# A change to a kernel

A Trainium2 kernel in raw Bass. Each change is traced through the code before it is run; then its result is given, and at the end why.

## The inputs

The reference program's inputs, by name, type and shape:

~~~text
x: float32 [128, 64, 256]
adj: float32 [64, 64]
L0_gnn_W1: float32 [512, 256]
L0_gnn_b1: float32 [512]
L0_gnn_g1: float32 [512]
L0_gnn_be1: float32 [512]
L0_gnn_W2: float32 [256, 512]
L0_gnn_b2: float32 [256]
L0_gnn_g2: float32 [256]
L0_gnn_be2: float32 [256]
L1_gnn_Wc: float32 [256, 256]
L1_gnn_bc: float32 [256]
L1_gnn_g1: float32 [256]
L1_gnn_be1: float32 [256]
L1_gnn_Wq: float32 [256, 256]
L1_gnn_Wk: float32 [256, 256]
L1_gnn_Wv: float32 [256, 256]
L1_gnn_Wo: float32 [256, 256]
L1_gnn_bo: float32 [256]
L1_gnn_g2: float32 [256]
L1_gnn_be2: float32 [256]
L1_gnn_W1: float32 [256, 512]
L1_gnn_b1: float32 [512]
L1_gnn_W2: float32 [512, 256]
L1_gnn_b2: float32 [256]
L1_gnn_g3: float32 [256]
L1_gnn_be3: float32 [256]
L2_gnn_Wg0: float32 [256, 256]
L2_gnn_bg0: float32 [256]
L2_gnn_Wg1: float32 [256, 256]
L2_gnn_bg1: float32 [256]
L2_gnn_Wih: float32 [4, 1024, 256]
L2_gnn_Whh: float32 [4, 1024, 256]
L2_gnn_bih: float32 [4, 1024]
L2_gnn_bhh: float32 [4, 1024]
L3_gnn_W: float32 [256, 256]
L3_gnn_a: float32 [512, 1]
~~~

## The kernel

This version passes the check below. Parts that the changes do not touch are left out, as marked.

~~~python
from contextlib import ExitStack
import concourse.bass as bass
from concourse import mybir
F32 = mybir.dt.float32
F16 = mybir.dt.float16
ALU = mybir.AluOpType
ACT = mybir.ActivationFunctionType
AX = mybir.AxisListType
P = 128
BATCH, NODES, DIM = 128, 64, 256
HID = 2 * DIM
HEADS = 4
# ... lines 13 to 15 left out
KT = DIM // P
HT = HID // P
TILE = 512
BLK = TILE // P
TILE_BATCHES = TILE // NODES
TILES = BATCH * NODES // TILE
STREAMS = 2
ROUNDS = TILES // STREAMS
BANKS = 4
EPS = 1e-5
WSCALE = 256.0
UNSCALE = 1.0 / WSCALE
# ... lines 28 to 34 left out
UNIT = 1024
def weight_places():
    at, place = 0, {}
# ... lines 38 to 44 left out
COLS = [("b1", HT), ("g1", HT), ("be1", HT), ("b2", KT), ("g2", KT), ("be2", KT), ("l1_b1", HT),
        ("bih", SKIPS * GATES // P), ("bhh", SKIPS * GATES // P), ("a", 2 * KT)]
ROWS = ["bc", "g1", "be1", "bo", "g2", "be2", "b2", "g3", "be3", "bg0", "bg1"]
def col_places():
    at, place = 0, {}
    for name, n in COLS:
        place[name] = (at, n)
# ... lines 52 to 57 stand in the diff
GATE_I, GATE_F, GATE_G, GATE_O = range(4)
NORMS = 7
LN_L0, LN_G1, LN_G2, LN_G3, LN_L1, LN_L2, LN_L3 = range(NORMS)
def cell_width(c):
    p = CELLS[c][0]
    return TILE // 2 if p == 1 else TILE_BATCHES * (NODES // p)
def cell_tokens(buf, c):
    p, step, first = CELLS[c]
    if first is not None:
        return buf[:, :, first:first + TILE // 2]
    windows = NODES // p
    return buf.rearrange("q k (b t) -> q k b t", t=NODES)[:, :, :, step:step + (windows - 1) * p + 1:p]
def like_cell(ap, c):
    p, _, first = CELLS[c]
    return ap if first is not None else ap.rearrange("q k (b w) -> q k b w", b=TILE_BATCHES)
def is_last_step(c):
    return CELLS[c][1] == CELLS[c][0] - 1
def build(nc, x, adj, adj_t, wpack, w3t, cols, rows, out):
    ctx = ExitStack()
    with ctx:
        def sb(name, shape, dt=F32):
            return ctx.enter_context(nc.sbuf_tensor(name, shape, dt))
        def sem(name):
            return ctx.enter_context(nc.semaphore(name))
# ... lines 82 to 101 left out
        xa = [sb(f"xa_{s}", [P, BLK, DIM]) for s in range(STREAMS)]
        t = [sb(f"t_{s}", [P, BLK, DIM]) for s in range(STREAMS)]
        x1 = [sb(f"x1_{s}", [P, BLK, DIM]) for s in range(STREAMS)]
        xb = [sb(f"xb_{s}", [P, BLK, DIM]) for s in range(STREAMS)]
        hl_a = [sb(f"hl_a_{s}", [P, 2, KT, TILE], F16) for s in range(STREAMS)]
        hl_b = [sb(f"hl_b_{s}", [P, 2, KT, TILE], F16) for s in range(STREAMS)]
        pool_mem = [sb(f"pool_mem_{s}", [P, 5 * KT * TILE]) for s in range(STREAMS)]
        stats = [sb(f"stats_{s}", [P, BLK, 6]) for s in range(STREAMS)]
        mv = [sb(f"mv_{s}", [P, BLK, 2]) for s in range(STREAMS)]
        ve = [sb(f"ve_{s}", [P, BLK]) for s in range(STREAMS)]
# ... lines 112 to 118 stand in the diff
        bnst1 = sb("bnst1", [P, HT, TILES, 6])
        bnst2 = sb("bnst2", [P, KT, TILES, 6])
        ps = [ctx.enter_context(nc.psum_tensor(f"ps_{s}", [P, BANKS, 512], F32)) for s in range(STREAMS)]
        h_dram = nc.dram_tensor("h_scratch", [TILES, P, HT, TILE], F32, kind="Internal").ap()
        o_dram = nc.dram_tensor("o_scratch", [TILES, P, KT, TILE], F32, kind="Internal").ap()
        x_tiles = x.rearrange("(r s b2 b) n d -> r s (b n) b2 d", r=ROUNDS, s=STREAMS, b=P // NODES)
        out_tiles = out.rearrange("(r s b2 b) n d -> r s (b n) b2 d", r=ROUNDS, s=STREAMS, b=P // NODES)
        h_tiles = h_dram.rearrange("(r s) p m n -> r s p m n", s=STREAMS)
        o_tiles = o_dram.rearrange("(r s) p m n -> r s p m n", s=STREAMS)
        def weight(name, k, c0, n):
            at, width = W_AT[name]
            a = at + k * width + c0
            return w_hi[:, a:a + n], w_lo[:, a:a + n]
# ... lines 132 to 138 left out
        def product(o, l, r, first, last):
            nc.tensor.matmul(o, l[0], r[0], start=first, stop=False, skip_group_check=True)
            nc.tensor.matmul(o, l[0], r[1], start=False, stop=False, skip_group_check=True)
            return nc.tensor.matmul(o, l[1], r[0], start=False, stop=last, skip_group_check=True)
        def zeros_like(ap):
            z = zero[:, 0:1]
            while len(z.shape) < len(ap.shape):
                z = z.unsqueeze(1)
            return z.broadcast_to(list(ap.shape))
# ... lines 148 to 152 left out
        with ExitStack() as pctx:
# ... lines 154 to 189 left out
            WA = ps[1][:, 0, 0:2 * KT]
# ... lines 191 to 333 left out
                def store(s, n):
                    sp.wait_ge(hid_out[s], n * HT + 1)
                    sp.dma_start(h_tiles[bass.ds(n - 1, 1), s].rearrange("o p m n -> (o p) m n"), hid[s])\
                        .then_inc(hid_stored[s], 16)
# ... lines 338 to 422 left out
                nc.vector.tensor_tensor(bn1[:, 0, :], vecs("g1"), small[:, 24:24 + HT], ALU.mult).then_inc(bn_step, 1)
# ... lines 424 to 432 left out
        with ExitStack() as pctx:
            def psems(name):
                return [pctx.enter_context(nc.semaphore(f"{name}_{s}")) for s in range(STREAMS)]
# ... lines 436 to 446 left out
                def store(s, n):
                    sp.wait_ge(o_out[s], n * KT + 1)
                    sp.dma_start(o_tiles[bass.ds(n - 1, 1), s].rearrange("o p m n -> (o p) m n"), act_in[s][:, :, :])\
                        .then_inc(o_stored[s], 16)
# ... lines 451 to 486 left out
                def high(s, n):
                    pool.wait_ge(o_ps[s], n)
                    for m in range(HT):
                        pool.wait_ge(rel[s], n * HT - (HT - 1 - m))
                        nc.gpsimd.tensor_tensor(hl[s][m // KT][:, 0, m % KT, :], hid[s][:, m, :],
                                                zero[:, 0:1].broadcast_to([P, TILE]), ALU.add).then_inc(rel_hi[s], 1)
# ... lines 493 to 499 left out
            def _(dve):
# ... lines 501 to 504 left out
                def low(s, n):
                    for m in range(HT):
                        dve.wait_ge(rel_hi[s], n * HT - (HT - 1 - m))
                        nc.vector.tensor_tensor(hl[s][m // KT][:, 1, m % KT, :], hid[s][:, m, :],
                                                hl[s][m // KT][:, 0, m % KT, :], ALU.subtract).then_inc(rel_lo[s], 1)
# ... lines 510 to 529 left out
                nc.vector.tensor_tensor(bn2[:, 0, :], vecs("g2"), small[:, 24:24 + KT], ALU.mult).then_inc(bn_step, 1)
                dve.wait_ge(bn_step, KT + 2)
                nc.vector.tensor_tensor(small[:, 32:32 + KT], m_v[:, :, 0], bn2[:, 0, :], ALU.mult).then_inc(bn_step, 1)
# ... lines 533 to 535 left out
            def _(pe):
                def second(s, n):
                    pe.wait_ge(o_out[s], n * KT - KT + 1)
                    for k in range(HT):
                        pe.wait_ge(rel_lo[s], n * HT - (HT - 1 - k))
                        half = hl[s][k // KT]
                        for m in range(KT):
                            mm = product(ps[s][:, m, :], weight("l0_w2", k, m * P, P),
                                         (half[:, 0, k % KT, :], half[:, 1, k % KT, :]), k == 0, k == HT - 1)
                    mm.then_inc(o_ps[s], 1)
# ... lines 546 to 548 left out
        with ExitStack() as pctx:
            def psems(name):
                return [pctx.enter_context(nc.semaphore(f"{name}_{s}")) for s in range(STREAMS)]
            x_in, o_in, out_stored, banks_free = (psems(n) for n in ("x_in", "o_in", "out_stored", "banks_free"))
            y_ok, y_ps = psems("y_ok"), psems("y_ps")
# ... lines 554 to 557 left out
            scaled_ok, shifted_ok, pre_ok, x1_ok, x2_ok = (
                psems(n) for n in ("scaled_ok", "shifted_ok", "pre_ok", "x1_ok", "x2_ok"))
            q_ps, k_ps, v_ps, q_ok, k_ok, v_ok = (psems(n) for n in ("q_ps", "k_ps", "v_ps", "q_ok", "k_ok", "v_ok"))
# ... lines 561 to 563 left out
            gate_ps, gate_ok, ig_ok, fc_ok, c_ok, tanh_ok, h_ok, h_hi, h_lo = (
                psems(n) for n in ("gate_ps", "gate_ok", "ig_ok", "fc_ok", "c_ok", "tanh_ok", "h_ok", "h_hi", "h_lo"))
            hf_ps, wh_ps, wh_ok, s_ps, s1_ok, e_ok, lrelu_ok, emask_ok, enmax_ok, eexp_ok, einv_ok, att_ps, att_t, av_ps = (
                psems(n) for n in ("hf_ps", "wh_ps", "wh_ok", "s_ps", "s1_ok", "e_ok", "lrelu_ok", "emask_ok", "enmax_ok",
                                   "eexp_ok", "einv_ok", "att_ps", "att_t", "av_ps"))
            XP, X1T, OT, X2T, XBT, H0, H1, XCT = range(8)
            FEATS = 8
# ... lines 571 to 576 stand in the diff
                return n * each - (each - 1 - j)
            GATE_LIST = [[GATE_I, GATE_G, GATE_O] if CELLS[c][1] == 0 else [GATE_I, GATE_G, GATE_F, GATE_O]
                         for c in range(NCELL)]
            GATE_AT = [sum(len(g) for g in GATE_LIST[:c]) for c in range(NCELL)]
            NGATE = sum(len(g) for g in GATE_LIST)
            STEPPED = [c for c in range(NCELL) if CELLS[c][1] > 0]
# ... lines 583 to 596 left out
            gates = [m[:, 0:2048].rearrange("p (g n) -> p g n", g=4) for m in mem]
            cell_c = [m[:, 2048:2560] for m in mem]
            cell_t = [m[:, 2560:3072] for m in mem]
            cell_h = [m[:, 3072:3584] for m in mem]
            cell_hl = [m[:, 3584:4096].bitcast(F16).rearrange("p (c n) -> p c n", c=2) for m in mem]
            state = [m[:, 4096:5120].rearrange("p (k n) -> p k n", k=KT) for m in mem]
            state_hl = feat_dst[H1]
# ... lines 604 to 608 left out
            xc = x1
            block = pctx.enter_context(nc.Block())
            @block.sync
            def _(sp):
                def load_o(s, r):
                    sp.dma_start(act_in[s][:, :, :], o_tiles[bass.ds(r, 1), s].rearrange("o p m n -> (o p) m n"))\
                        .then_inc(o_in[s], 16)
                def load_x(s, r):
                    sp.dma_start(xa[s][:, :, :], x_tiles[bass.ds(r, 1), s].rearrange("o p b d -> (o p) b d"))\
                        .then_inc(x_in[s], 16)
                def store(s, n):
# ... lines 620 to 637 stand in the diff
                    sp.wait_ge(out_stored[s], 16 * ROUNDS + 1)
            @block.tensor
            def _(pe):
                def turn_y(s, n):
                    pe.wait_ge(banks_free[s], n)
                    pe.wait_ge(y_ok[s], n * KT)
                    for f in range(KT):
                        for b in range(BLK):
                            mm = nc.tensor.transpose(by_token(s, 0)[:, b, f * P:(f + 1) * P],
                                                     act_in[s][:, f, b * P:(b + 1) * P], ident[:, :])
                    mm.then_inc(y_ps[s], 1)
                def chebyshev(s, n):
                    pe.wait_ge(ln_out[s], at(n, NORMS, LN_L0))
                    for f in range(KT):
                        for b in range(BLK):
                            mm = nc.tensor.matmul(by_feature(s, feat_bank[XP])[:, f, b * P:(b + 1) * P],
                                                  xa[s][:, b, f * P:(f + 1) * P], cheb_t[:, :], start=True, stop=True)
                    mm.then_inc(feat_ps[s], 1)
                def dense(s, src, name, bank):
                    kts = src.shape[2]
                    for b in range(BLK):
                        for k in range(kts):
                            mm = product(by_token(s, bank)[:, b, :],
# ... lines 661 to 663 left out
                def conv(s, n):
                    pe.wait_ge(feat_lo[s], at(n, FEATS, XP))
                    dense(s, hl_a[s][:, :, :, :], "wc", 0).then_inc(hc_ps[s], 1)
                def turn(s, src, j):
                    for f in range(KT):
                        for b in range(BLK):
                            mm = nc.tensor.transpose(by_feature(s, feat_bank[j])[:, f, b * P:(b + 1) * P],
                                                     src[s][:, b, f * P:(f + 1) * P], ident[:, :])
                    mm.then_inc(feat_ps[s], 1)
# ... lines 673 to 689 stand in the diff
                        if b == 2:
                            pe.wait_ge(v_ok[s], n)
                        for h in range(HEADS):
                            d = slice(h % 2 * HEAD_DIM, h % 2 * HEAD_DIM + HEAD_DIM)
                            mm = nc.tensor.matmul(score(s, b, h), q[s][d, h // 2, b * P:(b + 1) * P],
                                                  kk[s][d, h // 2, b * P:(b + 1) * P], start=True, stop=True)
                            if b % 2 == 1 and h >= HEADS - 2:
                                mm.then_inc(score_ps[s], 1)
                def turn_probs(s, n):
                    for b in range(BLK):
# ... lines 700 to 702 left out
                        for h in range(HEADS):
                            mm = nc.tensor.transpose(ps[s][:, SCORE_BANK[b], h * P:(h + 1) * P], prob[s][:, b, h, :],
                                                     ident[:, :])
                        mm.then_inc(prob_ps[s], 1)
                def attend(s, n):
                    pe.wait_ge(prob_t[s], n * BLK)
                    for b in range(BLK):
                        for h in range(HEADS):
                            d = slice(h % 2 * HEAD_DIM, h % 2 * HEAD_DIM + HEAD_DIM)
                            mm = nc.tensor.matmul(ps[s][d, feat_bank[OT] + h // 2, b * P:(b + 1) * P],
                                                  vv[s][:, b, h * HEAD_DIM:(h + 1) * HEAD_DIM], prob_tr[s][:, b, h, :],
                                                  start=True, stop=True)
                    mm.then_inc(feat_ps[s], 1)
                def attn_out(s, n):
                    pe.wait_ge(feat_lo[s], at(n, FEATS, OT))
                    dense(s, hl_a[s][:, :, :, :], "wo", 2).then_inc(wo_ps[s], 1)
# ... lines 719 to 721 left out
                def mlp_up(s, n):
                    pe.wait_ge(feat_lo[s], at(n, FEATS, X2T))
# ... lines 724 to 735 left out
                def gcn_dense(s, n, j):
                    pe.wait_ge(feat_lo[s], at(n, FEATS, (XBT, H0)[j]))
                    dense(s, (hl_a, hl_b)[j][s][:, :, :, :], ("wg0", "wg1")[j], 2).then_inc(wg_ps[s], 1)
# ... lines 739 to 745 left out
                def cell(s, n, c):
# ... lines 747 to 764 left out
                    if step > 0:
                        pe.wait_ge(h_lo[s], at(n, NCELL, c - 1))
                        for j, g in enumerate(GATE_LIST[c]):
# ... lines 768 to 773 left out
                            mm.then_inc(gate_ps[s], 1)
                def turn_state(s, n):
                    pe.wait_ge(h_ok[s], n * NCELL)
                    pe.wait_ge(gate_ok[s], n * NGATE)
                    for f in range(KT):
                        for b in range(BLK):
                            mm = nc.tensor.transpose(by_token(s, 0)[:, b, f * P:(f + 1) * P],
                                                     state[s][:, f, b * P:(b + 1) * P], ident[:, :])
                    mm.then_inc(hf_ps[s], 1)
                def turn_xc(s, n):
                    pe.wait_ge(ln_out[s], at(n, NORMS, LN_L2))
                    turn(s, xc, XCT)
                def gat_dense(s, n):
                    pe.wait_ge(feat_lo[s], at(n, FEATS, XCT))
                    src = hl_b[s]
# ... lines 789 to 791 left out
                    for b in range(BLK):
                        for k in range(KT):
                            mm = product(ps[s][:, 3, b:b + 1],
                                         (src[:, 0, k, b * P:(b + 1) * P], src[:, 1, k, b * P:(b + 1) * P]),
                                         (wa1[:, 0, k:k + 1], wa1[:, 1, k:k + 1]), k == 0, k == KT - 1)
                    mm.then_inc(s_ps[s], 1)
                    dense(s, src[:, :, :, :], "w3", 0).then_inc(wh_ps[s], 1)
                def turn_att(s, n):
                    pe.wait_ge(eexp_ok[s], n)
                    for b in range(BLK):
                        mm = nc.tensor.transpose(ps[s][:, 2, b * P:(b + 1) * P], att[s][:, b, :], ident[:, :])
                    mm.then_inc(att_ps[s], 1)
                def gat_mix(s, n):
                    pe.wait_ge(wh_ok[s], n)
                    pe.wait_ge(att_t[s], n)
                    for b in range(BLK):
# ... lines 808 to 829 stand in the diff
                    act.wait_ge(o_in[s], n * 16)
                    for m in range(KT):
                        nc.scalar.activation(act_in[s][:, m, :], act_in[s][:, m, :], ACT.Identity,
                                             bias=bn2[:, 1, m:m + 1], scale=bn2[:, 0, m:m + 1]).then_inc(y_ok[s], 1)
                def ln_apply(s, n, j, dst):
                    act.wait_ge(ln_nmr[s], at(n, NORMS, j))
                    for b in range(BLK):
                        op = nc.scalar.activation(dst[s][:, b, :], t[s][:, b, :], ACT.Identity, bias=nmr[s][:, b:b + 1],
                                                  scale=rstd[s][:, b:b + 1])
                    op.then_inc(ln_out[s], 1)
                def high(s, n, j):
# ... lines 841 to 850 stand in the diff
                    for b in range(BLK):
                        act.wait_ge(nmax_ok[s], at(n, BLK, b))
                        for h in range(HEADS):
# ... lines 854 to 857 left out
                def take_probs(s, n):
                    for b in range(BLK):
                        act.wait_ge(prob_ps[s], at(n, BLK, b))
                        nc.scalar.copy(prob_tr[s][:, b, :, :], ps[s][:, SCORE_BANK[b], :]
                                       .rearrange("p (h n) -> p h n", h=HEADS)).then_inc(prob_t[s], 1)
                def gelus(s, n):
                    for m in range(HT):
                        act.wait_ge(w1_ps[s], at(n, HT, m))
                        nc.scalar.activation(gelu[s][:, m, :], ps[s][:, HID_BANK[m], :], ACT.Gelu, bias=vec("l1_b1", m),
                                             scale=UNSCALE).then_inc(gelu_ok[s], 1)
                def cell(s, n, c):
                    p = CELLS[c][0]
                    w = cell_width(c)
                    if c == 1:
                        act.wait_ge(h_ok[s], at(n, NCELL, 0))
                    for j, g in enumerate(GATE_LIST[c]):
                        act.wait_ge(gate_ps[s], gate_at(n, c, j))
                        for m in range(KT):
                            bias = ((p - 1) * 4 + g) * KT + m
                            op = nc.scalar.activation(gates[s][:, g, m * w:(m + 1) * w], ps[s][:, g, m * w:(m + 1) * w],
                                                      ACT.Tanh if g == GATE_G else ACT.Sigmoid,
                                                      bias=lstm_b[:, bias:bias + 1], scale=UNSCALE)
                        op.then_inc(gate_ok[s], 1)
                    act.wait_ge(c_ok[s], at(n, NCELL, c))
                    nc.scalar.activation(cell_t[s][:, 0:KT * w], cell_c[s][:, 0:KT * w], ACT.Tanh).then_inc(tanh_ok[s], 1)
                def take_wh(s, n):
                    act.wait_ge(wh_ps[s], n)
                    nc.scalar.activation(wh[s], by_token(s, 0), ACT.Copy, scale=UNSCALE).then_inc(wh_ok[s], 1)
                def gat_exps(s, n):
                    act.wait_ge(enmax_ok[s], n)
                    for b in range(BLK):
                        op = nc.scalar.activation(att[s][:, b, :], att[s][:, b, :], ACT.Exp, bias=smax[s][:, b:b + 1],
                                                  accum_out=ssum[s][:, b:b + 1])
                    op.then_inc(eexp_ok[s], 1)
# ... lines 892 to 926 stand in the diff
                    pool.wait_ge(ln_ve[s], at(n, NORMS, j))
                    nc.gpsimd.tensor_tensor(rstd[s][:, :], ve[s][:, :], nhalf[:, 0:BLK], ALU.pow).then_inc(ln_rstd[s], 1)
                def scale(s, n, j, name):
                    pool.wait_ge(ln_out[s], at(n, NORMS, j))
                    nc.gpsimd.tensor_tensor(t[s][:, :, :], t[s][:, :, :], row_of(name), ALU.mult).then_inc(scaled_ok[s], 1)
                def x1_bias(s, n):
                    pool.wait_ge(x1_ok[s], n)
                    pool.wait_ge(out_stored[s], n * 16 - 15)
                    nc.gpsimd.tensor_tensor(xb[s][:, :, :], x1[s][:, :, :], row_of("bo"), ALU.add).then_inc(pre_ok[s], 1)
                def probs(s, n):
                    for b in range(BLK):
                        pool.wait_ge(inv_ok[s], at(n, BLK, b))
                        nc.gpsimd.tensor_tensor(prob[s][:, b, :, :], prob[s][:, b, :, :],
                                                ssum[s][:, b * HEADS:(b + 1) * HEADS].unsqueeze(2)
                                                .broadcast_to([P, HEADS, P]), ALU.mult).then_inc(prob_ok[s], 1)
                def x2_bias(s, n):
                    pool.wait_ge(x2_ok[s], n)
                    nc.gpsimd.tensor_tensor(xb[s][:, :, :], x1[s][:, :, :], row_of("b2"), ALU.add).then_inc(pre_ok[s], 1)
                def gelu_high(s, n):
                    for m in range(HT):
                        pool.wait_ge(gelu_ok[s], at(n, HT, m))
                        nc.gpsimd.tensor_tensor(gelu_hl[s][:, 0, m, :], gelu[s][:, m, :],
                                                zero[:, 0:1].broadcast_to([P, TILE]), ALU.add)\
                            .then_inc(gelu_hi[s], 1)
                def xa_bias(s, n):
# ... lines 952 to 987 stand in the diff
                    nc.vector.memset(small[:, 42 + s:43 + s], 0.0).then_inc(banks_free[s], 1)
                    nc.vector.memset(small[:, 44 + s:45 + s], 0.0).then_inc(out_stored[s], 1)
                held = [0]
                def wait_apart(semaphore, value):
                    dve.wait_ge(semaphore, value)
                    nc.vector.memset(hold[:, held[0]:held[0] + 1], 0.0)
                    held[0] += 1
                def ln(s, n, j):
# ... lines 996 to 1004 left out
                    nc.vector.tensor_scalar(ve[s][:, :], mv[s][:, :, 1], EPS, None, ALU.add).then_inc(ln_ve[s], 1)
                def ln_shift(s, n, j):
                    dve.wait_ge(ln_rstd[s], at(n, NORMS, j))
                    nc.vector.scalar_tensor_tensor(nmr[s][:, :], mv[s][:, :, 0], -1.0, rstd[s][:, :], ALU.mult, ALU.mult)\
                        .then_inc(ln_nmr[s], 1)
                def add_y(s, n):
                    dve.wait_ge(x_in[s], n * 16)
                    dve.wait_ge(y_ps[s], n)
                    nc.vector.tensor_tensor(t[s][:, :, :], by_token(s, 0), xa[s][:, :, :], ALU.add).then_inc(t_ok[s], 1)
                    ln(s, n, LN_L0)
                def low(s, n, j):
# ... lines 1016 to 1018 left out
                    if j in feat_relu:
                        nc.vector.scalar_tensor_tensor(lo, src, 0.0, hi, ALU.max, ALU.subtract).then_inc(feat_lo[s], 1)
                    else:
                        nc.vector.tensor_tensor(lo, src, hi, ALU.subtract).then_inc(feat_lo[s], 1)
                def conv_bias(s, n):
                    dve.wait_ge(hc_ps[s], n)
                    nc.vector.scalar_tensor_tensor(t[s][:, :, :], by_token(s, 0), UNSCALE, row_of("bc"), ALU.mult, ALU.add)\
                        .then_inc(t_ok[s], 1)
                    ln(s, n, LN_G1)
# ... lines 1028 to 1033 left out
                def take_v(s, n):
                    dve.wait_ge(v_ps[s], n)
                    nc.vector.tensor_scalar(vv[s], by_token(s, 0), UNSCALE, None, ALU.mult).then_inc(v_ok[s], 1)
# ... lines 1037 to 1049 left out
                def invert_sums(s, n):
                    for b in range(BLK):
                        dve.wait_ge(exp_ok[s], at(n, BLK, b))
                        part = ssum[s][:, b * HEADS:(b + 1) * HEADS]
                        nc.vector.reciprocal(part, part).then_inc(inv_ok[s], 1)
# ... lines 1055 to 1060 left out
                def make_x2(s, n):
                    dve.wait_ge(scaled_ok[s], at(n, 3, 1))
                    nc.vector.tensor_tensor(x1[s][:, :, :], t[s][:, :, :], row_of("be2"), ALU.add).then_inc(x2_ok[s], 1)
                def gelu_low(s, n):
                    for m in range(HT):
                        dve.wait_ge(gelu_hi[s], at(n, HT, m))
                        nc.vector.tensor_tensor(gelu_hl[s][:, 1, m, :], gelu[s][:, m, :], gelu_hl[s][:, 0, m, :],
                                                ALU.subtract).then_inc(gelu_lo[s], 1)
                def add_mlp(s, n):
                    dve.wait_ge(pre_ok[s], at(n, 3, 1))
# ... lines 1071 to 1074 left out
                def add_xa(s, n):
                    dve.wait_ge(pre_ok[s], at(n, 3, 2))
                    dve.wait_ge(scaled_ok[s], at(n, 3, 2))
                    nc.vector.tensor_tensor(t[s][:, :, :], t[s][:, :, :], xb[s][:, :, :], ALU.add).then_inc(t_ok[s], 1)
                    ln(s, n, LN_L1)
                def gcn_bias(s, n, j):
                    dve.wait_ge(wg_ps[s], at(n, 2, j))
                    nc.vector.scalar_tensor_tensor(wg[s], by_token(s, 2), UNSCALE, row_of(("bg0", "bg1")[j]), ALU.mult,
                                                   ALU.add).then_inc(wg_ok[s], 1)
                def cell(s, n, c):
# ... lines 1085 to 1087 left out
                    if CELLS[c][1] == 0:
                        dve.wait_ge(gate_ok[s], gate_at(n, c, 1))
                        nc.vector.tensor_tensor(cc, g[GATE_I], g[GATE_G], ALU.mult).then_inc(c_ok[s], 1)
                    else:
                        i = STEPPED.index(c)
                        dve.wait_ge(gate_ok[s], gate_at(n, c, 1))
                        nc.vector.tensor_tensor(g[GATE_I], g[GATE_I], g[GATE_G], ALU.mult).then_inc(ig_ok[s], 1)
                        dve.wait_ge(gate_ok[s], gate_at(n, c, 2))
                        nc.vector.tensor_tensor(cc, cc, g[GATE_F], ALU.mult).then_inc(fc_ok[s], 1)
                        dve.wait_ge(fc_ok[s], at(n, len(STEPPED), i))
                        nc.vector.tensor_tensor(cc, cc, g[GATE_I], ALU.add).then_inc(c_ok[s], 1)
                    dve.wait_ge(tanh_ok[s], at(n, NCELL, c))
                    if is_last_step(c):
                        h, hi, lo = (cell_tokens(x, c) for x in
                                     (state[s], state_hl[s][:, 0, :, :], state_hl[s][:, 1, :, :]))
                        o, th = (like_cell(x.rearrange("q (k w) -> q k w", k=KT), c) for x in (g[GATE_O], tc))
                    else:
# ... lines 1105 to 1110 stand in the diff
                    dve.wait_ge(hf_ps[s], n)
                    nc.vector.tensor_tensor(t[s][:, :, :], by_token(s, 0), xb[s][:, :, :], ALU.add).then_inc(t_ok[s], 1)
                    ln(s, n, LN_L2)
                def gat_logits(s, n):
                    dve.wait_ge(s_ps[s], n)
                    nc.vector.tensor_scalar(s1[s], ps[s][:, 3, 0:BLK], UNSCALE, None, ALU.mult).then_inc(s1_ok[s], 1)
# ... lines 1117 to 1132 left out
                def gat_sums(s, n):
                    dve.wait_ge(eexp_ok[s], n)
                    nc.vector.reciprocal(ssum[s][:, 0:BLK], ssum[s][:, 0:BLK]).then_inc(einv_ok[s], 1)
                def add_gat(s, n):
                    dve.wait_ge(einv_ok[s], n)
                    dve.wait_ge(av_ps[s], n)
                    for b in range(BLK):
                        op = nc.vector.scalar_tensor_tensor(t[s][:, b, :], by_token(s, 0)[:, b, :], ssum[s][:, b:b + 1],
                                                            xc[s][:, b, :], ALU.mult, ALU.add)
                    op.then_inc(t_ok[s], 1)
                    ln(s, n, LN_L3)
# ... lines 1144 to 1187 stand in the diff
    from concourse.bass_utils import run_bass_kernel_spmd
    given = {k: np.asarray(v) for k, v in inputs.items()}
    def turned(a):
        return np.swapaxes(a, -1, -2)
    mats = {"l0_w1": turned(given["L0_gnn_W1"]), "l0_w2": turned(given["L0_gnn_W2"]), "wc": given["L1_gnn_Wc"],
            "wq": given["L1_gnn_Wq"], "wk": given["L1_gnn_Wk"], "wv": given["L1_gnn_Wv"], "wo": given["L1_gnn_Wo"],
            "w1": given["L1_gnn_W1"], "w2": given["L1_gnn_W2"], "wg0": given["L2_gnn_Wg0"], "wg1": given["L2_gnn_Wg1"],
# ... lines 1195 to 1216 left out
    args = [nc.dram_tensor(k, v.shape, mybir.dt.from_np(v.dtype), kind="ExternalInput").ap() for k, v in arrays.items()]
# ... lines 1218 to 1221 left out
~~~

## The check

Each version is built for the chip and then run in the instruction-level simulator with its race detector on. The run must end, and the outputs must be finite and agree with the reference within bounds. A version can fail by a data race, a semaphore race, a deadlock, NaN or inf, wrong values, a read of memory that it has not written, or a refusal by the build. The simulator fills memory that was never written with NaN and refuses most reads of bytes that still belong to an earlier tile.

## Change 1, to the kernel above

~~~diff
--- before.py
+++ after.py
@@ -52,6 +52,24 @@
         at += n
     return place, at
 C_AT, C_COLS = col_places()
+SECOND, FIRST = "second", "first"
+SCHEDULE = [
+    (SECOND, "turn_xb"), (FIRST, "turn_y"), (SECOND, "gcn0"), (SECOND, "mix0"), (FIRST, "cheb"), (SECOND, "gcn1"),
+    (SECOND, "mix1"), (FIRST, "conv"), (SECOND, "cell0"), (SECOND, "cell1"), (FIRST, "turn_x1"), (SECOND, "cell2"),
+    (FIRST, "q"), (SECOND, "cell3"), (FIRST, "k"), (FIRST, "v"), (SECOND, "cell4"), (FIRST, "scores"), (SECOND, "cell5"),
+    (FIRST, "turn_probs"), (SECOND, "cell6"), (FIRST, "attend"), (SECOND, "cell7"), (FIRST, "attn_out"),
+    (SECOND, "cell8"), (FIRST, "turn_x2"), (SECOND, "cell9"), (FIRST, "mlp_up"), (SECOND, "cell10"),
+    (FIRST, "mlp_down"), (SECOND, "turn_state"), (SECOND, "turn_xc"), (SECOND, "gat"), (SECOND, "turn_att"),
+    (SECOND, "gat_mix")]
+def beside(second, first):
+    given = {SECOND: second, FIRST: first}
+    return [(name, *given[half]) for half, name in SCHEDULE if given[half] is not None]
+def opening():
+    return beside(None, (0, 1))
+def rounds(n):
+    return beside((0, n), (1, n)) + beside((1, n), (0, n + 1))
+def closing():
+    return beside((0, ROUNDS), (1, ROUNDS)) + beside((1, ROUNDS), None)
 CELLS = [(1, 0, 0), (1, 0, TILE // 2)]
 CELLS += [(p, step, None) for p in range(2, SKIPS + 1) for step in range(p)]
 NCELL = len(CELLS)
@@ -112,7 +130,7 @@
         rstd = [sb(f"rstd_{s}", [P, BLK]) for s in range(STREAMS)]
         nmr = [sb(f"nmr_{s}", [P, BLK]) for s in range(STREAMS)]
         zero = sb("zero", [P, 1])
-        hold = sb("hold", [P, 32])
+        hold = sb("hold", [P, 128])
         nhalf = sb("nhalf", [P, 2 * BLK])
         smax = [sb(f"smax_{s}", [P, BLK * HEADS]) for s in range(STREAMS)]
         ssum = [sb(f"ssum_{s}", [P, BLK * HEADS]) for s in range(STREAMS)]
@@ -571,6 +589,8 @@
             feat_dst = [hl_a, hl_b, hl_a, hl_b, hl_a, hl_b, hl_a, hl_b]
             feat_bank = [2, 2, 0, 0, 0, 0, 0, 2]
             feat_relu = [H0, H1]
+            FEAT_OF = {"cheb": XP, "turn_x1": X1T, "attend": OT, "turn_x2": X2T, "turn_xb": XBT, "mix0": H0, "mix1": H1,
+                       "turn_xc": XCT}
             SCORE_BANK = [2, 3, 0, 1]
             HID_BANK = [2, 3, 0, 1]
             def at(n, each, j):
@@ -620,18 +640,18 @@
                     sp.wait_ge(ln_out[s], at(n, NORMS, LN_L3))
                     sp.dma_start(out_tiles[bass.ds(n - 1, 1), s].rearrange("o p b d -> (o p) b d"), xb[s][:, :, :])\
                         .then_inc(out_stored[s], 16)
+                def load_next(s, n):
+                    sp.wait_ge(y_ps[s], n)
+                    load_o(s, n)
+                    sp.wait_ge(pre_ok[s], n * 3)
+                    load_x(s, n)
                 for s in range(STREAMS):
                     load_o(s, 0)
                     load_x(s, 0)
-                with sp.Fori(1, ROUNDS) as r:
-                    for s in range(STREAMS):
-                        sp.wait_ge(y_ps[s], r)
-                        load_o(s, r)
-                    for s in range(STREAMS):
-                        sp.wait_ge(pre_ok[s], r * 3)
-                        load_x(s, r)
-                    for s in range(STREAMS):
-                        store(s, r)
+                with sp.Fori(1, ROUNDS) as n:
+                    for s in range(STREAMS):
+                        load_next(s, n)
+                        store(s, n)
                 for s in range(STREAMS):
                     store(s, ROUNDS)
                 for s in range(STREAMS):
@@ -673,17 +693,21 @@
                 def turn_x1(s, n):
                     pe.wait_ge(x1_ok[s], n)
                     turn(s, x1, X1T)
-                def qkv(s, n):
+                def query(s, n):
                     pe.wait_ge(feat_lo[s], at(n, FEATS, X1T))
+                    rows_of(s, "wq", 0).then_inc(q_ps[s], 1)
+                def key(s, n):
+                    rows_of(s, "wk", 2).then_inc(k_ps[s], 1)
+                def value(s, n):
+                    pe.wait_ge(q_ok[s], n)
+                    dense(s, hl_b[s][:, :, :, :], "wv", 0).then_inc(v_ps[s], 1)
+                def rows_of(s, name, bank):
                     src = hl_b[s]
-                    for name, bank, done in (("wq", 0, q_ps), ("wk", 2, k_ps)):
-                        for m in range(KT):
-                            for k in range(KT):
-                                mm = product(ps[s][:, bank + m, :], weight(name, k, m * P, P),
-                                             (src[:, 0, k, :], src[:, 1, k, :]), k == 0, k == KT - 1)
-                        mm.then_inc(done[s], 1)
-                    pe.wait_ge(q_ok[s], n)
-                    dense(s, src[:, :, :, :], "wv", 0).then_inc(v_ps[s], 1)
+                    for m in range(KT):
+                        for k in range(KT):
+                            mm = product(ps[s][:, bank + m, :], weight(name, k, m * P, P),
+                                         (src[:, 0, k, :], src[:, 1, k, :]), k == 0, k == KT - 1)
+                    return mm
                 def scores(s, n):
                     pe.wait_ge(k_ok[s], n)
                     for b in range(BLK):
@@ -808,22 +832,25 @@
                         mm = nc.tensor.matmul(by_token(s, 0)[:, b, :], att_tr[s][:, b, :], wh[s][:, b, :],
                                               start=True, stop=True)
                     mm.then_inc(av_ps[s], 1)
-                with pe.Fori(1, ROUNDS + 1) as n:
-                    for stage in (turn_y, chebyshev, conv, turn_x1, qkv, scores, turn_probs, attend, attn_out, turn_x2,
-                                  mlp_up, mlp_down, turn_xb):
-                        for s in range(STREAMS):
-                            stage(s, n)
-                    for j in range(2):
-                        for s in range(STREAMS):
-                            gcn_dense(s, n, j)
-                        for s in range(STREAMS):
-                            gcn_mix(s, n, j)
-                    for c in range(NCELL):
-                        for s in range(STREAMS):
-                            cell(s, n, c)
-                    for stage in (turn_state, turn_xc, gat_dense, turn_att, gat_mix):
-                        for s in range(STREAMS):
-                            stage(s, n)
+                steps = {"turn_y": turn_y, "cheb": chebyshev, "conv": conv, "turn_x1": turn_x1, "q": query, "k": key,
+                         "v": value, "scores": scores, "turn_probs": turn_probs, "attend": attend, "attn_out": attn_out,
+                         "turn_x2": turn_x2, "mlp_up": mlp_up, "mlp_down": mlp_down, "turn_xb": turn_xb,
+                         "turn_state": turn_state, "turn_xc": turn_xc, "gat": gat_dense, "turn_att": turn_att,
+                         "gat_mix": gat_mix}
+                def run(name, s, n):
+                    if name.startswith("cell"):
+                        cell(s, n, int(name[4:]))
+                    elif name[:3] in ("gcn", "mix"):
+                        (gcn_dense if name[:3] == "gcn" else gcn_mix)(s, n, int(name[3:]))
+                    else:
+                        steps[name](s, n)
+                for name, s, n in opening():
+                    run(name, s, n)
+                with pe.Fori(1, ROUNDS) as r:
+                    for name, s, n in rounds(r):
+                        run(name, s, n)
+                for name, s, n in closing():
+                    run(name, s, n)
             @block.scalar
             def _(act):
                 def norm_y(s, n):
@@ -841,10 +868,11 @@
                     act.wait_ge(feat_ps[s], at(n, FEATS, j))
                     nc.scalar.activation(feat_dst[j][s][:, 0, :, :], by_feature(s, feat_bank[j]),
                                          ACT.Relu if j in feat_relu else ACT.Copy).then_inc(feat_hi[s], 1)
-                def take_qk(s, n):
+                def take_q(s, n):
                     act.wait_ge(q_ps[s], n)
                     nc.scalar.activation(q[s], by_feature(s, 0), ACT.Copy, scale=UNSCALE * HEAD_DIM ** -0.5)\
                         .then_inc(q_ok[s], 1)
+                def take_k(s, n):
                     act.wait_ge(k_ps[s], n)
                     nc.scalar.activation(kk[s], by_feature(s, 2), ACT.Copy, scale=UNSCALE).then_inc(k_ok[s], 1)
                 def exps(s, n):
@@ -892,35 +920,47 @@
                 def take_att(s, n):
                     act.wait_ge(att_ps[s], n)
                     nc.scalar.copy(att_tr[s], ps[s][:, 2, :].rearrange("p (b n) -> p b n", b=BLK)).then_inc(att_t[s], 1)
-                with act.Fori(1, ROUNDS + 1) as n:
-                    def each(stage, *args):
-                        for s in range(STREAMS):
-                            stage(s, n, *args)
-                    each(norm_y)
-                    each(ln_apply, LN_L0, xa)
-                    each(high, XP)
-                    each(ln_apply, LN_G1, t)
-                    each(high, X1T)
-                    each(take_qk)
-                    each(exps)
-                    each(take_probs)
-                    each(high, OT)
-                    each(ln_apply, LN_G2, t)
-                    each(high, X2T)
-                    each(gelus)
-                    each(ln_apply, LN_G3, t)
-                    each(ln_apply, LN_L1, xb)
-                    each(high, XBT)
-                    each(high, H0)
-                    each(high, H1)
-                    for c in range(NCELL):
-                        each(cell, c)
-                    each(ln_apply, LN_L2, xc)
-                    each(high, XCT)
-                    each(take_wh)
-                    each(gat_exps)
-                    each(take_att)
-                    each(ln_apply, LN_L3, xb)
+                def run(name, s, n):
+                    if name == "turn_y":
+                        norm_y(s, n)
+                        ln_apply(s, n, LN_L0, xa)
+                    elif name == "conv":
+                        ln_apply(s, n, LN_G1, t)
+                    elif name == "q":
+                        take_q(s, n)
+                    elif name == "k":
+                        take_k(s, n)
+                    elif name == "scores":
+                        exps(s, n)
+                    elif name == "turn_probs":
+                        take_probs(s, n)
+                    elif name == "attn_out":
+                        ln_apply(s, n, LN_G2, t)
+                    elif name == "mlp_up":
+                        gelus(s, n)
+                    elif name == "mlp_down":
+                        ln_apply(s, n, LN_G3, t)
+                        ln_apply(s, n, LN_L1, xb)
+                    elif name.startswith("cell"):
+                        cell(s, n, int(name[4:]))
+                    elif name == "turn_state":
+                        ln_apply(s, n, LN_L2, xc)
+                    elif name == "gat":
+                        take_wh(s, n)
+                        gat_exps(s, n)
+                    elif name == "turn_att":
+                        take_att(s, n)
+                    elif name == "gat_mix":
+                        ln_apply(s, n, LN_L3, xb)
+                    elif name in FEAT_OF:
+                        high(s, n, FEAT_OF[name])
+                for name, s, n in opening():
+                    run(name, s, n)
+                with act.Fori(1, ROUNDS) as r:
+                    for name, s, n in rounds(r):
+                        run(name, s, n)
+                for name, s, n in closing():
+                    run(name, s, n)
             @block.gpsimd
             def _(pool):
                 def ln_root(s, n, j):
@@ -952,36 +992,46 @@
                     pool.wait_ge(t_ok[s], at(n, NORMS, LN_G3))
                     nc.gpsimd.tensor_tensor(xb[s][:, :, :], xa[s][:, :, :], row_of("be3"), ALU.add).then_inc(pre_ok[s], 1)
                 def cell(s, n, c):
-                    pool.wait_ge(h_ok[s], at(n, NCELL, c))
                     w = cell_width(c)
+                    o, th, hi = gates[s][:, GATE_O, 0:KT * w], cell_t[s][:, 0:KT * w], cell_hl[s][:, 0, 0:KT * w]
                     if is_last_step(c):
-                        h = cell_tokens(state[s], c)
-                        nc.gpsimd.tensor_tensor(cell_tokens(state_hl[s][:, 0, :, :], c), h, zeros_like(h), ALU.add)\
-                            .then_inc(h_hi[s], 1)
-                    else:
-                        h = cell_h[s][:, 0:KT * w]
-                        nc.gpsimd.tensor_tensor(cell_hl[s][:, 0, 0:KT * w], h, zeros_like(h), ALU.add).then_inc(h_hi[s], 1)
-                with pool.Fori(1, ROUNDS + 1) as n:
-                    def each(stage, *args):
-                        for s in range(STREAMS):
-                            stage(s, n, *args)
-                    each(ln_root, LN_L0)
-                    each(ln_root, LN_G1)
-                    each(scale, LN_G1, "g1")
-                    each(x1_bias)
-                    each(probs)
-                    each(ln_root, LN_G2)
-                    each(scale, LN_G2, "g2")
-                    each(x2_bias)
-                    each(gelu_high)
-                    each(xa_bias)
-                    each(ln_root, LN_G3)
-                    each(scale, LN_G3, "g3")
-                    each(ln_root, LN_L1)
-                    for c in range(NCELL):
-                        each(cell, c)
-                    each(ln_root, LN_L2)
-                    each(ln_root, LN_L3)
+                        o, th = (like_cell(x.rearrange("q (k w) -> q k w", k=KT), c) for x in (o, th))
+                        hi = cell_tokens(state_hl[s][:, 0, :, :], c)
+                    pool.wait_ge(tanh_ok[s], at(n, NCELL, c))
+                    nc.gpsimd.tensor_tensor(hi, o, th, ALU.mult).then_inc(h_hi[s], 1)
+                def run(name, s, n):
+                    if name == "turn_y":
+                        ln_root(s, n, LN_L0)
+                    elif name == "conv":
+                        ln_root(s, n, LN_G1)
+                        scale(s, n, LN_G1, "g1")
+                        x1_bias(s, n)
+                    elif name == "scores":
+                        probs(s, n)
+                    elif name == "attn_out":
+                        ln_root(s, n, LN_G2)
+                        scale(s, n, LN_G2, "g2")
+                        x2_bias(s, n)
+                    elif name == "mlp_up":
+                        gelu_high(s, n)
+                    elif name == "mlp_down":
+                        ln_root(s, n, LN_G3)
+                        xa_bias(s, n)
+                        scale(s, n, LN_G3, "g3")
+                        ln_root(s, n, LN_L1)
+                    elif name.startswith("cell"):
+                        cell(s, n, int(name[4:]))
+                    elif name == "turn_state":
+                        ln_root(s, n, LN_L2)
+                    elif name == "gat_mix":
+                        ln_root(s, n, LN_L3)
+                for name, s, n in opening():
+                    run(name, s, n)
+                with pool.Fori(1, ROUNDS) as r:
+                    for name, s, n in rounds(r):
+                        run(name, s, n)
+                for name, s, n in closing():
+                    run(name, s, n)
             @block.vector
             def _(dve):
                 for s in range(STREAMS):
@@ -1105,6 +1155,7 @@
                         h, hi, lo = cell_h[s][:, 0:KT * w], cell_hl[s][:, 0, 0:KT * w], cell_hl[s][:, 1, 0:KT * w]
                         o, th = g[GATE_O], tc
                     nc.vector.tensor_tensor(h, o, th, ALU.mult).then_inc(h_ok[s], 1)
+                    dve.wait_ge(h_ok[s], at(n, NCELL, c))
                     dve.wait_ge(h_hi[s], at(n, NCELL, c))
                     nc.vector.tensor_tensor(lo, h, hi, ALU.subtract).then_inc(h_lo[s], 1)
                 def add_state(s, n):
@@ -1144,44 +1195,52 @@
                 def end_tile(s, n):
                     ln_shift(s, n, LN_L3)
                     nc.vector.memset(small[:, 42 + s:43 + s], 0.0).then_inc(banks_free[s], 1)
-                with dve.Fori(1, ROUNDS + 1) as n:
-                    def each(stage, *args):
-                        for s in range(STREAMS):
-                            stage(s, n, *args)
-                    each(add_y)
-                    each(ln_shift, LN_L0)
-                    each(low, XP)
-                    each(conv_bias)
-                    each(ln_shift, LN_G1)
-                    each(make_x1)
-                    each(low, X1T)
-                    each(take_v)
-                    each(mask_scores)
-                    each(invert_sums)
-                    each(low, OT)
-                    each(add_attn)
-                    each(ln_shift, LN_G2)
-                    each(make_x2)
-                    each(low, X2T)
-                    each(gelu_low)
-                    each(add_mlp)
-                    each(ln_shift, LN_G3)
-                    each(add_xa)
-                    each(ln_shift, LN_L1)
-                    each(low, XBT)
-                    each(gcn_bias, 0)
-                    each(low, H0)
-                    each(gcn_bias, 1)
-                    each(low, H1)
-                    for c in range(NCELL):
-                        each(cell, c)
-                    each(add_state)
-                    each(ln_shift, LN_L2)
-                    each(low, XCT)
-                    each(gat_logits)
-                    each(gat_sums)
-                    each(add_gat)
-                    each(end_tile)
+                def run(name, s, n):
+                    if name == "turn_y":
+                        add_y(s, n)
+                        ln_shift(s, n, LN_L0)
+                    elif name == "conv":
+                        conv_bias(s, n)
+                        ln_shift(s, n, LN_G1)
+                        make_x1(s, n)
+                    elif name == "v":
+                        take_v(s, n)
+                    elif name == "scores":
+                        mask_scores(s, n)
+                        invert_sums(s, n)
+                    elif name == "attn_out":
+                        add_attn(s, n)
+                        ln_shift(s, n, LN_G2)
+                        make_x2(s, n)
+                    elif name == "mlp_up":
+                        gelu_low(s, n)
+                    elif name == "mlp_down":
+                        add_mlp(s, n)
+                        ln_shift(s, n, LN_G3)
+                        add_xa(s, n)
+                        ln_shift(s, n, LN_L1)
+                    elif name.startswith("gcn"):
+                        gcn_bias(s, n, int(name[3:]))
+                    elif name.startswith("cell"):
+                        cell(s, n, int(name[4:]))
+                    elif name == "turn_state":
+                        add_state(s, n)
+                        ln_shift(s, n, LN_L2)
+                    elif name == "gat":
+                        gat_logits(s, n)
+                        gat_sums(s, n)
+                    elif name == "gat_mix":
+                        add_gat(s, n)
+                        end_tile(s, n)
+                    elif name in FEAT_OF:
+                        low(s, n, FEAT_OF[name])
+                for name, s, n in opening():
+                    run(name, s, n)
+                with dve.Fori(1, ROUNDS) as r:
+                    for name, s, n in rounds(r):
+                        run(name, s, n)
+                for name, s, n in closing():
+                    run(name, s, n)
 def kernel(**inputs):
     import numpy as np
     import concourse.bacc as bacc
~~~

### Trace

1. Hunks in order.
 - SCHEDULE, `opening`, `rounds` and `closing`: one instruction order, pairing one stream's second half with the other's first half.
 - `hold`: 32 to 128 columns.
 - FEAT_OF: maps names to feature indices.
 - Sync: `load_next` then `store` per stream (act_in, xa, xb; y_ps, pre_ok, ln_out, out_stored).
 - PE: qkv is split into query, key and value (banks 0 to 3; q_ps, k_ps, v_ps). The loop runs the schedule.
 - Act: take_qk is split. The loop runs the schedule.
 - Pool: `cell` now multiplies gates[GATE_O] by cell_t into hi after tanh_ok, where it used to convert h after h_ok. xa_bias moves behind ln_root(LN_G3).
 - DVE: `cell` gains a wait on h_ok. The loop runs the schedule.

2. Coverage. TILES = 8192/512 = 16 and ROUNDS = 8. Opening emits first(0,1). rounds(1) emits second(0,1) with first(1,1), then second(1,1) with first(0,2). A middle trip, r=4, emits second(0,4)/first(1,4), then second(1,4)/first(0,5). The last trip, r=7, ends with first(0,8). Closing emits second(0,8)/first(1,8), then second(1,8). Each half of each stream appears once for n=1..8, and per stream first(n) precedes second(n), which precedes first(n+1), on every compute engine.

3. Are there enough `hold` columns? `held[0]` advances at each emitted wait_apart. The old body emitted each stage twice (two streams). Now first halves are emitted 1+2+1=4 times and second halves 2+2=4 times. The old use fitted 32, so the new use is at most 64, under 128. The buffer grows by 384 bytes per partition. The other allocations are partly unseen, so no total can be formed.

4. Can sync deadlock? In trip 1, `load_next(0,1)` needs y_ps[0]>=1 and pre_ok[0]>=3, both from the opening. `store(0,1)` needs ln_out from second(0,1). `load_next(1,1)` needs first(1,1), which runs beside that half. `store(1,1)` follows second(1,1). Meanwhile first(0,2) uses tile index 1, loaded before store(0,1). Its x1_bias waits out_stored[0] >= 17, which is the initial 1 plus 16 from store(0,1), already issued. In trip 7, load_next(1,7) loads the tile that first(1,8) uses in closing, and store(1,7) follows second(1,7), which the last trip contains. The final stores use n=8. No cycle appears.

5. Do the engines wait in crossed order? All four walk the same name list. Within "v", PE waits q_ok, which Act makes at the earlier "q". Within "scores", DVE masks, Act exponentiates, DVE inverts and Pool multiplies, with forward dependencies only. Within "mlp_down", Pool takes the LN_G3 root, then xa_bias on t_ok of LN_G3. ln_ve comes after t_ok, so the move only delays. DVE's make-up of ln_shift(G3), then add_xa on pre_ok and scaled_ok, is met by the next Pool lines. The order is consistent.

6. Does the interleave mix memory between streams? ps, gates, cell_t, state, hl_a, hl_b, t, xa and xb are indexed by s. Apart from Pool's xa_bias move, each stream's own sequence is unchanged, and turn_y still waits banks_free[s] >= n, raised by end_tile. `key` has no wait of its own, but it directly follows `query` in stream order as before, with Act's latest earlier reader of banks 2 and 3 belonging to X1T, whose feat_lo `query` waits for. The gap between the two adds only work on the other stream's banks.

7. Pool `cell` operands. Inputs are fp32 SBUF and the output is fp16 SBUF, with no PSUM, so the GPSIMD access rule is kept. For a last step, `like_cell` and `cell_tokens` reshape exactly as DVE does for h. For c=0, w=256, giving o and th [128,512] rearranged to (2,256) and hi = hl_b[:,0,:,0:256]; shapes agree. The value fp16(o*th) may differ from the earlier two-step rounding only slightly, and lo = h - hi absorbs it.

8. Is the data ready for Pool? tanh_ok for c follows Act's GATE_O activation in Act's strict FIFO, and DVE reads O under the same wait. The write of hi against old readers: for stepped cells PE read the old cell_hl to make gate_ps, which leads to gate_ok, c_ok and tanh_ok. DVE's lo(c-1) precedes c_ok(c). This RAW and WAR side closes.

9. Who protects Pool's new reads from Act's next cell? Pool now reads gates[:, GATE_O, 0:512] and cell_t[:, 0:512]. For cell_t: Act writes it for c=1 after c_ok(1). DVE issues c_ok(1) after `dve.wait_ge(h_hi[s], at(n, NCELL, 0))` in cell 0. Pool's read is therefore finished, and that part closes.

10. gates[GATE_O] at c=1. Act executes `if c == 1: act.wait_ge(h_ok[s], at(n, NCELL, 0))`, which for n=1 is h_ok >= 1. That increment sits on DVE's `tensor_tensor(h, o, th, ALU.mult)` and says nothing about Pool. Formerly DVE was the only reader of O, so this wait was complete; Pool read only h. Now Pool's product starts on the same tanh_ok as DVE's, in parallel. Act's remaining waits are `gate_ps[s] >= gate_at(n, 1, j)` for j=0,1,2, then the write of gates[:, GATE_O, 0:512] from bank 3: the same bytes.

11. Does PE carry the missing order? CELLS[1] is (1, 0, 256), so step is 0 and the printed `pe.wait_ge(h_lo[s], at(n, NCELL, c - 1))` under `if step > 0` is skipped. Lines 747 to 764 are left out. Cell 1 takes tokens 256..511 of the H1 features while cell 0 writes tokens 0..255 of state_hl, so cell 1 does not need h_lo(0). Act's dedicated c==1 wait would have had no purpose if gate_ps(1) already followed h_lo(0). The printed lines give no edge from h_hi(0) to Act's O write.

12. Could the interleave supply an edge? SCHEDULE has cell0 and cell1 adjacent, with no first-half stage between, so Act meets no other Pool result after Pool's cell 0. The Trainium skill puts Pool's two-input op near twice DVE's time (4497 against 2293 ns at N=2048), so h_ok can come well before h_hi. Pool may also be late from the other stream's "conv" work (scale, x1_bias), which it must finish before cell 0.

13. Later cells. For step>0, PE waits h_lo(c-1), which follows h_hi(c-1), so gate_ps is ordered. c=2 has p=2 and step 0, and reads the state_hl that layer 1 wrote; its wait lies in the omitted lines, but its data need h_lo(1). The same applies at c=5 and the next layer start. Only c=1 stands open. After the last cell, add_state on DVE is behind h_hi(last), so later reuse of the memory is ordered.

14. DVE's added h_ok wait: cell 0 of n=1 needs 1, given by the line above it. It is satisfiable and orders h before lo.

15. Weighing. The schedule, loads, shapes and counts hold. The open access is Act's overwrite of gates[GATE_O] in cell 1 against Pool's read in cell 0, guarded only by DVE's h_ok; it occurs on every tile of both streams. Stale or new values could follow, but a race detector should meet the unordered pair first. The forecast is a data race, with the omitted PE waits as the remaining doubt.

Verdict before the run: it fails with a data race (chance of passing: 12 in 100).

### Result

The version failed with a data race.

~~~text
RaceCondition: Single-core race (core 0)
WRITE(pool_mem_0) without proper synchronization with prior op READ(pool_mem_0) which is Pool instruction #103, but this WRITE is only synchronized with Pool instructions through #101.
Prior Instruction I-7165 :  PL TensorTensor wait:S[tanh_ok_0]>=R[Pool_tmp_7162] out=[dt.float16@hl_a_0_set:[[2048, 128], [512, 2], [1, 256]]] in=[dt.float32@pool_mem_0_set+1536:[[5120, 128], [1, 512]], dt.float32@pool_mem_0_set+2560:[[5120, 128], [1, 512]]] op=AluOpType.mult  update:S[h_hi_0]++1
Current Instruction I-6099 : ACT Activation wait:S[gate_ps_0]>=R[Activation_tmp_6096] out=[dt.float32@pool_mem_0_set+1536:[[5120, 128], [1, 256]]] in=[dt.float32@ps_0_set+1536:[[2048, 128], [1, 256]], dt.float32@lstm_b_set+6:[[32, 128], [1, 1]], 0.00390625, 0] func=ActivationFunctionType.Sigmoid 
~~~

## Trying a fix

Step 10 found it. The message's WRITE is Act I-6099, the Sigmoid into `pool_mem_0` at +1536, `gates[GATE_O]`; the unsynchronized READ is Pool instruction #103 (I-7165, updating `h_hi_0`). Act is ordered only through Pool #101. DVE's `h_ok` cannot cover it, so Act needs `h_hi` as well.

~~~diff
--- before.py
+++ after.py
@@ -899,4 +899,5 @@
                     if c == 1:
                         act.wait_ge(h_ok[s], at(n, NCELL, 0))
+                        act.wait_ge(h_hi[s], at(n, NCELL, 0))
                     for j, g in enumerate(GATE_LIST[c]):
                         act.wait_ge(gate_ps[s], gate_at(n, c, j))
~~~

Before cell 1 overwrites the gates, Act now waits for both readers of cell 0: DVE through `h_ok`, Pool through `h_hi`. Pool's product needs only `tanh_ok` of cell 0, already issued by Act, so no cycle forms. Later step-0 cells, 2, 4 and 7, likely follow `h_lo` through left-out PE waits. The remaining risk is a second fault in the new schedule that this race hid; no buffer or increment count changes. Chance of passing: 85 in 100.

The patched version passed the check.

The run confirms that the missing `h_hi` order was the fault the detector met, and that no second fault fails the check; the patched version was not run on a chip. The patch cures the fault. It gives up the overlap of Pool's cell 0 product with Act's cell 1 gate writes. The forecast guessed at left-out PE waits for cells 2, 4 and 7, and no run tested those alone. Only the write of `gates[GATE_O]` needs the new wait, so it could also stand inside the gate loop, just before that write; no run tested that place.

## Why change 1 failed

The rule is in the Trainium skill's architecture page: engines run independently, and unsynchronized access to the same memory is a real hazard. Before the change Pool read only `h`, so DVE was the sole reader of O and its own increment was enough for Act. A chip could put cell 1's O values into cell 0's `hi`. Not run.

The trace in hindsight. Steps 9 to 11 decided it: `h_hi` protects `cell_t`, but no wait on Pool stood before the overwrite of O, and cell 1 has step 0.

Step 7 is false in "hi = hl_b[:,0,:,0:256]". `state_hl = feat_dst[H1]`, H1 is 6, and that entry is `hl_a`, as the message prints.

Step 13 is false in "The same applies at c=5". Cell 5 is (3, 1), so its step is 1. The later step-0 cells are 2, 4 and 7.

Step 11 rested partly on left-out PE lines and inferred a missing edge from the purpose of Act's wait; the message settles that doubt. Step 13 leaves the waits of cell 2 and later step-0 cells to omitted lines; the patched version passes and adds no wait there.

To carry over. When a change makes another engine read a buffer, check that each later write of those bytes is ordered after that read, by a wait on the new reader or through a chain of waits over another engine, as `cell_t` was. Look especially where an existing wait covers only the old reader.
